# Attention scores moved to another PSUM bank, softmax normalised before the value product, and the per-chunk schedule reordered on PE, ACT, DVE and Pool

A Trainium2 kernel in raw Bass, reviewed for correctness before it was run.

## The reference

~~~python
import numpy as np
import jax
import jax.numpy as jnp
def _softmax(x, axis=-1):
    return jax.nn.softmax(x, axis=axis)
def _gelu(x):
    return jax.nn.gelu(x, approximate=True)
def _silu(x):
    return jax.nn.silu(x)
def _sigmoid(x):
    return jax.nn.sigmoid(x)
def _layernorm(x, axis=-1, eps=1e-05):
    m = jnp.mean(x, axis=axis, keepdims=True)
    v = jnp.var(x, axis=axis, keepdims=True)
    return (x - m) / jnp.sqrt(v + eps)
def _scatter_add(tgt, idx, src, axis=0):
    return tgt.at[idx].add(src)
def _segment_sum(src, seg, n):
    return jax.ops.segment_sum(src, seg, n)
kernel_name = 'mk_audio_tower_d1_tok_aud1d512_r4_2ed2b3'
def setup_inputs(seed: int=0):
    np.random.seed(seed)
    _w = jnp.asarray
    def _rec_inputs():
        import jax
        import jax.numpy as jnp
        _rk = jax.random.key(seed)
        x = -0.00238186 + 1.00146 * jax.random.normal(jax.random.fold_in(_rk, 1), (64, 5000), jnp.float32)
        return x
    x = _rec_inputs()
    def _L0_tok_setup():
        import jax, jax.numpy as jnp
        import numpy as np
        B, E, G, P = (8, 16, 5000, 128)
        MASK_DENSITY = 0.1
        key = jax.random.key(seed)
        k_x, k_w, k_m = jax.random.split(key, 3)
        x = jax.random.normal(k_x, (B, G), dtype=jnp.float32)
        weight = jax.random.normal(k_w, (E, G, P), dtype=jnp.float32) * 0.01
        bias = jnp.zeros((E, P), dtype=jnp.float32)
        mask = (jax.random.uniform(k_m, (G, P)) < MASK_DENSITY).astype(jnp.float32)
        return {'x': x, 'weight': weight, 'bias': bias, 'mask': mask}
    _L0_tok_all = _L0_tok_setup()
    _L0_tok_in = {k: v for k, v in _L0_tok_all.items() if k in ('weight', 'bias', 'mask')}
    del _L0_tok_all
    def _L0_attn_setup():
        import jax, jax.numpy as jnp
        import numpy as np
        D_MODEL = 128
        N_HEADS = 8
        DH = D_MODEL // N_HEADS
        Q_PROJ = D_MODEL // 2
        KV_PROJ = 2 * D_MODEL // 3
        ROPE_DIM = D_MODEL // 8
        R = ROPE_DIM // N_HEADS
        THETA = 10000.0
        EPS = 1e-05
        B, S = (2, 512)
        def layernorm(x, g, b):
            m = jnp.mean(x, axis=-1, keepdims=True)
            v = jnp.var(x, axis=-1, keepdims=True)
            return (x - m) * jax.lax.rsqrt(v + EPS) * g + b
        def rope_cos_sin(seq_len, dtype):
            inv_freq = THETA ** (-jnp.arange(0, R, 2, dtype=jnp.float32) / R)
            ang = jnp.arange(seq_len, dtype=jnp.float32)[:, None] * inv_freq
            cos = jnp.concatenate([jnp.cos(ang), jnp.cos(ang)], axis=-1)
            sin = jnp.concatenate([jnp.sin(ang), jnp.sin(ang)], axis=-1)
            return (cos.astype(dtype), sin.astype(dtype))
        def apply_rope(x, cos, sin):
            x1, x2 = jnp.split(x, 2, axis=-1)
            rot = jnp.concatenate([-x2, x1], axis=-1)
            return x * cos + rot * sin
        def _reference_tuple_inner(x, W_dq, W_uq, W_qr, W_dkv, W_ukv, W_kr, W_o, q_ln_g, q_ln_b, kv_ln_g, kv_ln_b):
            b, s, d = x.shape
            cq = layernorm(x @ W_dq, q_ln_g, q_ln_b)
            Q = (cq @ W_uq).reshape(b, s, N_HEADS, DH).transpose(0, 2, 1, 3)
            Qr = (cq @ W_qr).reshape(b, s, N_HEADS, R).transpose(0, 2, 1, 3)
            cos, sin = rope_cos_sin(s, x.dtype)
            Qr = apply_rope(Qr, cos, sin)
            q = jnp.concatenate([Q, Qr], axis=-1)
            ckv = layernorm(x @ W_dkv, kv_ln_g, kv_ln_b)
            KV = ckv @ W_ukv
            K, V = (KV[..., :D_MODEL], KV[..., D_MODEL:])
            K = K.reshape(b, s, N_HEADS, DH).transpose(0, 2, 1, 3)
            Kr = (x @ W_kr).reshape(b, s, N_HEADS, R).transpose(0, 2, 1, 3)
            Kr = apply_rope(Kr, cos, sin)
            k = jnp.concatenate([K, Kr], axis=-1)
            v = V.reshape(b, s, N_HEADS, DH).transpose(0, 2, 1, 3)
            scale = 1.0 / jnp.sqrt(jnp.asarray(DH + R, x.dtype))
            scores = jnp.einsum('bhqd,bhkd->bhqk', q, k) * scale
            mask = jnp.tril(jnp.ones((s, s), dtype=bool))
            scores = jnp.where(mask, scores, jnp.finfo(scores.dtype).min)
            attn = jax.nn.softmax(scores, axis=-1)
            out = jnp.einsum('bhqk,bhkd->bhqd', attn, v)
            out = out.transpose(0, 2, 1, 3).reshape(b, s, d)
            return (out @ W_o.T, ckv)
        key = jax.random.key(seed)
        ks = jax.random.split(key, 9)
        p = lambda k, shape: 0.01 * jax.random.normal(k, shape, jnp.float32)
        return {'x': jax.random.normal(ks[0], (B, S, D_MODEL), jnp.float32), 'W_dq': p(ks[1], (D_MODEL, Q_PROJ)), 'W_uq': p(ks[2], (Q_PROJ, D_MODEL)), 'W_qr': p(ks[3], (Q_PROJ, ROPE_DIM)), 'W_dkv': p(ks[4], (D_MODEL, KV_PROJ)), 'W_ukv': p(ks[5], (KV_PROJ, 2 * D_MODEL)), 'W_kr': p(ks[6], (D_MODEL, ROPE_DIM)), 'W_o': p(ks[7], (D_MODEL, D_MODEL)), 'q_ln_g': jnp.ones((Q_PROJ,), jnp.float32), 'q_ln_b': jnp.zeros((Q_PROJ,), jnp.float32), 'kv_ln_g': jnp.ones((KV_PROJ,), jnp.float32), 'kv_ln_b': jnp.zeros((KV_PROJ,), jnp.float32)}
    _L0_attn_all = _L0_attn_setup()
    _L0_attn_in = {k: v for k, v in _L0_attn_all.items() if k in ('W_dq', 'W_uq', 'W_qr', 'W_dkv', 'W_ukv', 'W_kr', 'W_o', 'q_ln_g', 'q_ln_b', 'kv_ln_g', 'kv_ln_b')}
    del _L0_attn_all
    def _L0_ffn_setup():
        import jax, jax.numpy as jnp
        import numpy as np
        E = 64
        K = 2
        D = 128
        H = 64
        NSH = 2
        ROUTE_SCALE = 2.5
        CAP = 256
        STD = 0.02
        key = jax.random.key(seed)
        ks = jax.random.split(key, 8)
        x = jax.random.normal(ks[0], (4, 512, D), dtype=jnp.float32)
        gate_w = jax.random.normal(ks[1], (E, D), dtype=jnp.float32) * STD
        w1 = jax.random.normal(ks[2], (E, D, H), dtype=jnp.float32) * STD
        w3 = jax.random.normal(ks[3], (E, D, H), dtype=jnp.float32) * STD
        w2 = jax.random.normal(ks[4], (E, H, D), dtype=jnp.float32) * STD
        sw1 = jax.random.normal(ks[5], (D, H * NSH), dtype=jnp.float32) * STD
        sw3 = jax.random.normal(ks[6], (D, H * NSH), dtype=jnp.float32) * STD
        sw2 = jax.random.normal(ks[7], (H * NSH, D), dtype=jnp.float32) * STD
        return {'x': x, 'gate_w': gate_w, 'w1': w1, 'w3': w3, 'w2': w2, 'sw1': sw1, 'sw3': sw3, 'sw2': sw2}
    _L0_ffn_all = _L0_ffn_setup()
    _L0_ffn_in = {k: v for k, v in _L0_ffn_all.items() if k in ('gate_w', 'w1', 'w3', 'w2', 'sw1', 'sw3', 'sw2')}
    del _L0_ffn_all
    return {'x': x, 'L0_tok_weight': _L0_tok_in['weight'], 'L0_tok_bias': _L0_tok_in['bias'], 'L0_tok_mask': _L0_tok_in['mask'], 'L0_attn_W_dq': _L0_attn_in['W_dq'], 'L0_attn_W_uq': _L0_attn_in['W_uq'], 'L0_attn_W_qr': _L0_attn_in['W_qr'], 'L0_attn_W_dkv': _L0_attn_in['W_dkv'], 'L0_attn_W_ukv': _L0_attn_in['W_ukv'], 'L0_attn_W_kr': _L0_attn_in['W_kr'], 'L0_attn_W_o': _L0_attn_in['W_o'], 'L0_attn_q_ln_g': _L0_attn_in['q_ln_g'], 'L0_attn_q_ln_b': _L0_attn_in['q_ln_b'], 'L0_attn_kv_ln_g': _L0_attn_in['kv_ln_g'], 'L0_attn_kv_ln_b': _L0_attn_in['kv_ln_b'], 'L0_ffn_gate_w': _L0_ffn_in['gate_w'], 'L0_ffn_w1': _L0_ffn_in['w1'], 'L0_ffn_w3': _L0_ffn_in['w3'], 'L0_ffn_w2': _L0_ffn_in['w2'], 'L0_ffn_sw1': _L0_ffn_in['sw1'], 'L0_ffn_sw3': _L0_ffn_in['sw3'], 'L0_ffn_sw2': _L0_ffn_in['sw2']}
def reference(x, L0_tok_weight, L0_tok_bias, L0_tok_mask, L0_attn_W_dq, L0_attn_W_uq, L0_attn_W_qr, L0_attn_W_dkv, L0_attn_W_ukv, L0_attn_W_kr, L0_attn_W_o, L0_attn_q_ln_g, L0_attn_q_ln_b, L0_attn_kv_ln_g, L0_attn_kv_ln_b, L0_ffn_gate_w, L0_ffn_w1, L0_ffn_w3, L0_ffn_w2, L0_ffn_sw1, L0_ffn_sw3, L0_ffn_sw2):
    import jax
    import jax.numpy as jnp
    def _L0_tok_ref(x, weight, bias, mask):
        import jax, jax.numpy as jnp
        import numpy as np
        B, E, G, P = (8, 16, 5000, 128)
        MASK_DENSITY = 0.1
        W = weight * mask[None, :, :]
        out = jnp.einsum('bg,egp->bep', x, W)
        return out + bias[None, :, :]
    def _L0_attn_ref(x, W_dq, W_uq, W_qr, W_dkv, W_ukv, W_kr, W_o, q_ln_g, q_ln_b, kv_ln_g, kv_ln_b):
        import jax, jax.numpy as jnp
        import numpy as np
        D_MODEL = 128
        N_HEADS = 8
        DH = D_MODEL // N_HEADS
        Q_PROJ = D_MODEL // 2
        KV_PROJ = 2 * D_MODEL // 3
        ROPE_DIM = D_MODEL // 8
        R = ROPE_DIM // N_HEADS
        THETA = 10000.0
        EPS = 1e-05
        B, S = (2, 512)
        def layernorm(x, g, b):
            m = jnp.mean(x, axis=-1, keepdims=True)
            v = jnp.var(x, axis=-1, keepdims=True)
            return (x - m) * jax.lax.rsqrt(v + EPS) * g + b
        def rope_cos_sin(seq_len, dtype):
            inv_freq = THETA ** (-jnp.arange(0, R, 2, dtype=jnp.float32) / R)
            ang = jnp.arange(seq_len, dtype=jnp.float32)[:, None] * inv_freq
            cos = jnp.concatenate([jnp.cos(ang), jnp.cos(ang)], axis=-1)
            sin = jnp.concatenate([jnp.sin(ang), jnp.sin(ang)], axis=-1)
            return (cos.astype(dtype), sin.astype(dtype))
        def apply_rope(x, cos, sin):
            x1, x2 = jnp.split(x, 2, axis=-1)
            rot = jnp.concatenate([-x2, x1], axis=-1)
            return x * cos + rot * sin
        def _reference_tuple_inner(x, W_dq, W_uq, W_qr, W_dkv, W_ukv, W_kr, W_o, q_ln_g, q_ln_b, kv_ln_g, kv_ln_b):
            b, s, d = x.shape
            cq = layernorm(x @ W_dq, q_ln_g, q_ln_b)
            Q = (cq @ W_uq).reshape(b, s, N_HEADS, DH).transpose(0, 2, 1, 3)
            Qr = (cq @ W_qr).reshape(b, s, N_HEADS, R).transpose(0, 2, 1, 3)
            cos, sin = rope_cos_sin(s, x.dtype)
            Qr = apply_rope(Qr, cos, sin)
            q = jnp.concatenate([Q, Qr], axis=-1)
            ckv = layernorm(x @ W_dkv, kv_ln_g, kv_ln_b)
            KV = ckv @ W_ukv
            K, V = (KV[..., :D_MODEL], KV[..., D_MODEL:])
            K = K.reshape(b, s, N_HEADS, DH).transpose(0, 2, 1, 3)
            Kr = (x @ W_kr).reshape(b, s, N_HEADS, R).transpose(0, 2, 1, 3)
            Kr = apply_rope(Kr, cos, sin)
            k = jnp.concatenate([K, Kr], axis=-1)
            v = V.reshape(b, s, N_HEADS, DH).transpose(0, 2, 1, 3)
            scale = 1.0 / jnp.sqrt(jnp.asarray(DH + R, x.dtype))
            scores = jnp.einsum('bhqd,bhkd->bhqk', q, k) * scale
            mask = jnp.tril(jnp.ones((s, s), dtype=bool))
            scores = jnp.where(mask, scores, jnp.finfo(scores.dtype).min)
            attn = jax.nn.softmax(scores, axis=-1)
            out = jnp.einsum('bhqk,bhkd->bhqd', attn, v)
            out = out.transpose(0, 2, 1, 3).reshape(b, s, d)
            return (out @ W_o.T, ckv)
        return _reference_tuple_inner(x, W_dq, W_uq, W_qr, W_dkv, W_ukv, W_kr, W_o, q_ln_g, q_ln_b, kv_ln_g, kv_ln_b)[0]
    def _L0_ffn_ref(x, gate_w, w1, w3, w2, sw1, sw3, sw2):
        import jax, jax.numpy as jnp
        import numpy as np
        E = 64
        K = 2
        D = 128
        H = 64
        NSH = 2
        ROUTE_SCALE = 2.5
        CAP = 256
        STD = 0.02
        bs, slen, d = x.shape
        xf = x.reshape(-1, d)
        logits = xf @ gate_w.T
        scores = jax.nn.sigmoid(logits.astype(jnp.float32))
        top_scores, top_idx = jax.lax.top_k(scores, K)
        top_scores = top_scores / (top_scores.sum(-1, keepdims=True) + 1e-20)
        top_scores = top_scores * ROUTE_SCALE
        flat_e = top_idx.reshape(-1)
        x_pairs = jnp.repeat(xf, K, axis=0)
        oh = jax.nn.one_hot(flat_e, E, dtype=jnp.int32)
        pos = jnp.take_along_axis(jnp.cumsum(oh, axis=0), flat_e[:, None], axis=1)[:, 0] - 1
        buf = jnp.zeros((E, CAP, d), dtype=xf.dtype).at[flat_e, pos].set(x_pairs, mode='drop')
        h = jax.nn.silu(jnp.einsum('ecd,edh->ech', buf, w1)) * jnp.einsum('ecd,edh->ech', buf, w3)
        y = jnp.einsum('ech,ehd->ecd', h, w2)
        valid = (pos < CAP)[:, None]
        y_pairs = jnp.where(valid, y[flat_e, jnp.minimum(pos, CAP - 1)], 0.0)
        routed = (y_pairs.reshape(-1, K, d) * top_scores[..., None].astype(xf.dtype)).sum(axis=1)
        shared = jax.nn.silu(xf @ sw1) * (xf @ sw3) @ sw2
        return (shared + routed).reshape(bs, slen, d)
    h = _L0_tok_ref(x, L0_tok_weight, L0_tok_bias, L0_tok_mask)
    h = h + _L0_attn_ref(_layernorm(h, axis=-1), L0_attn_W_dq, L0_attn_W_uq, L0_attn_W_qr, L0_attn_W_dkv, L0_attn_W_ukv, L0_attn_W_kr, L0_attn_W_o, L0_attn_q_ln_g, L0_attn_q_ln_b, L0_attn_kv_ln_g, L0_attn_kv_ln_b)
    h = h + _L0_ffn_ref(_layernorm(h, axis=-1), L0_ffn_gate_w, L0_ffn_w1, L0_ffn_w3, L0_ffn_w2, L0_ffn_sw1, L0_ffn_sw3, L0_ffn_sw2)
    return h
_drawn_inputs = setup_inputs
def setup_inputs(seed=0):
    import zlib
    import numpy as np
    out = dict(_drawn_inputs(seed))
    spreads = {'L0_tok_bias': (0.0, 0.1),
     'L0_attn_q_ln_g': (1.0, 0.6),
     'L0_attn_q_ln_b': (0.0, 2.0),
     'L0_attn_kv_ln_g': (1.0, 0.6),
     'L0_attn_kv_ln_b': (0.0, 0.8)}
    factors = {'L0_attn_W_dq': 57.432,
     'L0_attn_W_uq': 200.0,
     'L0_attn_W_qr': 60.746,
     'L0_attn_W_kr': 61.065}
    for name, (base, spread) in spreads.items():
        noise = np.random.default_rng([zlib.crc32(name.encode()), seed]).standard_normal(out[name].shape)
        drawn = base * np.exp(spread * noise) if base else spread * noise
        out[name] = jnp.asarray(drawn.astype(out[name].dtype))
    for name, factor in factors.items():
        out[name] = (out[name] * factor).astype(out[name].dtype)
    return out
~~~

## The kernel before

This version passed the check below.

Parts that the change does not touch are left out, as marked.

~~~python
import math
from contextlib import ExitStack
from itertools import islice
import numpy as np
import concourse.bass as bass
from concourse import mybir
ALU = mybir.AluOpType
ACT = mybir.ActivationFunctionType
AX = mybir.AxisListType
F32 = mybir.dt.float32
BF16 = mybir.dt.bfloat16
U32 = mybir.dt.uint32
I32 = mybir.dt.int32
P = 128
B, S, G, D = 64, 16, 5000, 128
NCH = 2 * B * (S // 2) // P
GC = G // P
GREM = G - GC * P
UC = GC // 3
UNITS = 6
RING = 2 * UNITS
NH, DH, R = 8, 16, 2
DK = DH + R
QP, KVP, RD = D // 2, 2 * D // 3, D // 8
E, H = 64, 64
SLOTS, SLOTS2 = 64, 32
NCH1 = 5
DIRECT = NCH - 2
ROWS = (E * SLOTS, E * SLOTS2)
PAIRS = E // 2
PG = 4
GROUPS1, GROUPS = ROWS[0] // (PG * P), sum(ROWS) // (PG * P)
ROUTE_SCALE = 2.5
CAP = 256
GATHERED_EARLY = 4
WREM = 16
LEAD = 3
TURNED_O, ATTENDED, TURNED_QK, PROJECTED, VALUED, TURNED_XF, GATED, RANKED, TURNED_XN = 0, 1, 2, 4, 6, 4, 5, 6, 10
STORED_FIRST = 6
SCATTERED = {4: (0,), 5: (1,), 6: (2, 3), 7: (4,)}
HELD = 4
EPS = 1e-5
NEG = -3.0e38
SCALE = 1.0 / math.sqrt(DK)
FAR = 100000.0
C_ID, C_IOTA, C_COS, C_SIN, C_PAR, C_W = 0, 128, 192, 208, 224, 226
C_QKV = 2 * P
M_BEFORE, M_UPTO, M_SAME, M_W = 0, P, 2 * P, 3 * P
def EXPERTS(g):
    slots = SLOTS if g < GROUPS1 else SLOTS2
    count = PG * P // slots
    return (g if g < GROUPS1 else g - GROUPS1) * count, count, slots
def X_BANK(i):
    return (0, 3, 4, 6, 0)[i]
def T_BANK(g):
    return 2 if g < GROUPS1 else (0, 2)[g % 2]
def U_BANK(g):
    return 5 if g == 1 else 1 if g < GROUPS1 else (1, 5)[g % 2]
def M_BANK(g):
    return 4 if g < GROUPS1 else (3, 4)[g % 2]
def Y_BANK(g):
    return 7 if g < GROUPS1 else (7, 6)[g % 2]
def S_BANK(i):
    return ((1, 5, 7), (0, 2, 3))[i]
def A_BANK(j):
    return {NCH - 2: 0, NCH - 1: 5}.get(j, 6)
def MASK_BANK(t):
    return (5, 7, 2)[t]
def SPLIT(t):
    return HELD + (2, 2, 4)[t]
def QUARTER(t, n):
    edges = (0, HELD, SPLIT(t), 10, UC)
    return edges[n], edges[n + 1]
def MID_TILE(g):
    return 4 if g == GROUPS1 - 1 else g % 2 + (0 if g < GROUPS1 else 2)
def shape_constants():
    c = np.zeros((P, C_W), np.float32)
    c[:, C_ID:C_ID + P] = np.eye(P)
    c[:, C_IOTA:C_IOTA + E] = np.arange(E)
    c[:, C_COS:C_COS + S] = np.cos(np.arange(S))
    c[:, C_SIN:C_SIN + S] = np.sin(np.arange(S))
    c[:, C_PAR:C_PAR + 2] = np.arange(P)[:, None] // SLOTS == np.arange(2)[None]
    return c
def order_masks():
    half, batch = np.arange(P) // B, np.arange(P) % B
    m = np.zeros((P, M_W), np.float32)
    m[:, M_BEFORE:M_BEFORE + P] = batch[:, None] < batch[None, :]
    m[:, M_UPTO:M_UPTO + P] = batch[:, None] <= batch[None, :]
    m[:, M_SAME:M_SAME + P] = batch[:, None] * 2 + half[:, None] < batch[None, :] * 2 + half[None, :]
    return m
def tower_kernel(nc, x, tok_w, tok_b, tok_mask, W_dq, W_uq, W_qr, W_dkv, W_ukv, W_kr, W_o,
                 q_ln_g, q_ln_b, kv_ln_g, kv_ln_b, gate_w, w1, w3, w2, sw1, sw3, sw2, consts, masks, out):
    with ExitStack() as ctx:
        def sb(name, shape, dt=F32):
            return ctx.enter_context(nc.sbuf_tensor(name, shape, dt))
        def sem(name):
            return ctx.enter_context(nc.semaphore(name))
        xs_dram, ys_dram = ([nc.dram_tensor(f"expert_{name}_{r + 1}", (ROWS[r], D), F32, kind="Internal").ap()
                             for r in range(2)] for name in ("inputs", "outputs"))
        bank = [ctx.enter_context(nc.psum_tensor(f"bank{i}", [P, 512], F32)) for i in range(8)]
# ... lines 101 to 152 left out
        def ring_view(a, n):
            return ring[:, a:a + n]
        xs = ring_view(0, sum(ROWS) * D // P).rearrange("p (i d) -> p i d", d=D)
        ys = ring_view(6144, sum(ROWS) * D // P).rearrange("p (i d) -> p i d", d=D)
# ... lines 157 to 164 left out
        hm = [mask[:, a:a + 512].rearrange("p (i d) -> p i d", d=D) for a in (0, 512, 1024, 1536, 4096)]
        gt = [mask[:, 3072 + 512 * i:3584 + 512 * i].rearrange("p (i h) -> p i h", h=2 * H) for i in range(2)]
        xst = w13[0:B].rearrange("p e a h -> p (e a h)")[:, 0:G]
        zeros = w13[:].rearrange("p e a h -> p (e a h)")[:, 6144:8192]
        wo, gw, mrem = hres[:, NCH - 1, :], hres[:, NCH - 2, :], hres[:, NCH - 3, :]
        xn = qkn[:, 0:D]
        rjunk = prod[:, 0:2 * E].rearrange("p (k e) -> p k e", k=2)
        m_in = ring_view(0, M_W)
        m_bf = ring_view(512, M_W // 2).bitcast(BF16)
        sel_bf = ring_view(1024, NCH * E // 2).bitcast(BF16).rearrange("p (j e) -> p j e", e=E)
        pick = ring_view(1536, E)
        gates = ring_view(2048, NCH * E).rearrange("p (j e) -> p j e", e=E)
        f_sil = ring_view(3072, 2 * H).rearrange("p (a h) -> p a h", h=H)
        f_mid = ring_view(3328, 2 * H)
        f_midT = ring_view(3584, P)
        def far(j):
            return bank[A_BANK(j)][:, 2 * P:2 * P + 2]
        def raw(j):
            return bank[A_BANK(j)][:, 0:(2 * j + 2) * NH]
        def o_raw(j):
            return bank[A_BANK(j)][:, P:P + D]
        more = [bank[1][:, 0:2 * D], bank[1][:, 2 * D:4 * D], bank[4][:]]
        query = bank[3][:, C_QKV:C_QKV + D].rearrange("p (h d) -> p h d", d=DH)
        query_rope = bank[3][:, C_QKV + D:C_QKV + D + RD].rearrange("p (r h) -> p h r", r=R)
        ident = cst[:, C_ID:C_ID + P]
        iota = cst[:, C_IOTA:C_IOTA + E]
        s_x, s_cst, s_rem, s_mrem = sem("x_in"), sem("cst_in"), sem("rem_in"), sem("mrem_in")
        s_pw, s_qw, s_tw, s_sw = sem("proj_w_in"), sem("qkv_w_in"), sem("turned_w_in"), sem("shared_w_in")
        s_mask = [sem(f"mask_in{t}") for t in range(3)]
        s_ring = [sem(f"ring_in{i}") for i in range(RING)]
        s_w13, s_w2 = sem("w13_in"), sem("w2_in")
        s_xs = [sem(f"xs_in{i}") for i in range(GROUPS // 2)]
        s_ones, s_onesx, s_ltri, s_zsrc, s_zero = (sem("ones_set"), sem("ones_row_set"), sem("ltri_set"),
                                                   sem("zero_source"), [sem("slots_zeroed_1"), sem("slots_zeroed_2")])
        s_xTp, s_xTs, s_wTp, s_wT, s_rope = (sem("x_transposed"), sem("xT_copied"), sem("w_transposed"),
                                             sem("wT_copied"), sem("rope_turned"))
        s_masked, s_pmask, s_remm, s_tok = sem("piece_masked"), sem("unit_masked_pool"), sem("rem_masked"), sem("third_summed")
        s_held = sem("mask_held")
        s_hres = sem("h_kept")
        s_var_h, s_var_qk, s_var_h2 = sem("variance_h"), sem("variance_qk"), sem("variance_h2")
# ... lines 205 to 209 left out
        s_prod, s_v = sem("keys_times_query"), sem("values")
        s_sc, s_p, s_o, s_oT, s_oTs, s_att = (sem("scores"), sem("probs"), sem("heads"), sem("o_transposed"),
                                              sem("oT_copied"), sem("attended"))
        s_xf, s_xfT, s_xfTs, s_gate = sem("xf"), sem("xf_transposed"), sem("xfT_copied"), sem("gate_logits")
# ... lines 214 to 241 left out
        def _(sp):
# ... lines 243 to 290 left out
            sp.wait_ge(s_tok, 3 * (NCH - 1))
            sp.wait_ge(s_scat[0], 16 * 2 * NCH1)
            for i in range(GROUPS1 // 2):
                load_slots(0, i)
# ... lines 295 to 299 left out
            for g in range(STORED_FIRST):
                store_group(g)
            sp.wait_ge(s_scat[1], 16 * 2 * (NCH - NCH1))
            for i in range(GROUPS1 // 2, GROUPS // 2):
                load_slots(1, i)
# ... lines 305 to 323 left out
        def _(pool):
# ... lines 325 to 333 left out
            pieces = iter([(j, q) for j in range(NCH) for q in range(UNITS)])
            def mask_pieces(n):
                for j, q in islice(pieces, n):
                    pool.wait_ge(s_ring[(j % 2) * UNITS + q], 16 * (j // 2 + 1))
# ... lines 338 to 340 left out
                    pool.tensor_tensor(unit(j, q, SPLIT(q // 2), UC), unit(j, q, SPLIT(q // 2), UC), mask[:, (m + SPLIT(q // 2)) * D:(m + UC) * D],
                                       ALU.mult).then_inc(s_pmask, 1)
            def root_h(j):
                root(s_var_h, j + 1, 0, 1, s_rstd_h)
            def root_qk(j):
                root(s_var_qk, j + 1, 1, 3, s_rstd_qk)
            def root_h2(j):
                root(s_var_h2, j + 1, 3, 4, s_rstd_h2)
            def scatter(j):
                if j == 0:
                    pool.wait_ge(s_zero[0], 32)
                if j == NCH1:
                    pool.wait_ge(s_zero[1], 16)
                pool.wait_ge(s_slot, j + 1)
                for k in range(2):
                    pool.indirect_dma_start(
                        out=xs_dram[j // NCH1], out_offset=bass.IndirectOffsetOnAxis(ap=s_idx[:, j, k:k + 1], axis=0),
                        in_=xf[:, j, :], in_offset=None, bounds_check=ROWS[j // NCH1] - 1, oob_is_err=False).then_inc(s_scat[j // NCH1], 16)
            for c in range(NCH):
                a, b, d = c - 1, c - 2, c - 3
                mask_pieces(1)
                if b >= 0:
                    root_qk(b)
                mask_pieces(1)
                if d >= 0:
                    root_h2(d)
                mask_pieces(1)
                if a >= 0:
                    root_h(a)
                mask_pieces(3)
                for j in SCATTERED.get(c, ()):
                    scatter(j)
            def mid(g):
                pool.wait_ge(s_sil, g + 1)
                if g >= 2:
                    pool.wait_ge(s_t2, g - 1)
                pool.tensor_tensor(hm[g % 2].rearrange("p i (a h) -> p i a h", a=2),
                                   sil[g % 2].rearrange("p i (a h) -> p i a h", a=1).to_broadcast([P, PG, 2, H]),
                                   gt[g % 2].rearrange("p i (a h) -> p i a h", a=2), ALU.mult).then_inc(s_hm, 1)
            pool.wait_ge(s_held, 4)
            pool.wait_ge(s_masked, 6)
            pool.wait_ge(s_pmask, UNITS * NCH)
            for i in (4, 2, 3):
                pool.memset(hm[i], 0.0).then_inc(s_hmz, 1)
            root_qk(NCH - 2)
            root_h(NCH - 1)
            root_qk(NCH - 1)
            root_h2(NCH - 3)
            mid(0)
            mid(1)
            mid(2)
            root_h2(NCH - 2)
            mid(3)
            scatter(NCH - 3)
            root_h2(NCH - 1)
            mid(4)
            scatter(NCH - 2)
            mid(5)
            scatter(NCH - 1)
            mid(6)
            def gather(j):
                r = j // NCH1
                for k in range(2):
                    pool.indirect_dma_start(
# ... lines 405 to 411 left out
            pool.wait_ge(s_ys, GROUPS)
            for j in range(GATHERED_EARLY, NCH1):
                gather(j)
            pool.wait_ge(s_yout[1], 16 * (GROUPS - GROUPS1))
            for j in range(NCH1, NCH):
                gather(j)
        @block.scalar
        def _(act):
            act.dma_start(cst[:], consts).then_inc(s_cst, 16)
            def hold_mask(t):
                act.wait_ge(s_mask[t], 16)
                act.copy(bank[MASK_BANK(t)][:], mask[:, t * UC * D:(t * UC + HELD) * D]).then_inc(s_held, 1)
            hold_mask(0)
            hold_mask(1)
# ... lines 426 to 465 left out
            def heads_k(j):
# ... lines 467 to 472 left out
                act.copy(kcat[:, 2 * j:2 * j + 2, :, 0:DH],
                         bank[3][:, 0:2 * D].rearrange("p (a h d) -> p a h d", a=2, d=DH)).then_inc(s_kv, 1)
            def heads_v(j):
                act.wait_ge(s_v, j + 1)
                act.copy(vcat[:, :, 2 * j:2 * j + 2].rearrange("p f a -> p a f"),
                         bank[3][:, 0:2 * D].rearrange("p (a f) -> p a f", a=2)).then_inc(s_kv, 1)
            def probs(j):
                n = 2 * j + 2
                act.wait_ge(s_sc, j + 1)
                act.activation(raw(j), sc[:, 0:n * NH], ACT.Exp, scale=SCALE).then_inc(s_p, 1)
            def copy_oT(j):
                act.wait_ge(s_oT, j + 1)
                act.copy(oT[:], bank[A_BANK(j)][:, 0:P]).then_inc(s_oTs, 1)
            def copy_xfT(j):
                act.wait_ge(s_xfT, j + 1)
                act.copy(xfT[:, P * j:P * j + P], bank[A_BANK(j)][:, 256:384]).then_inc(s_xfTs, 1)
            for c in range(NCH):
                a, b, d = c - 1, c - 2, c - 3
# ... lines 491 to 493 left out
                    act.wait_ge(s_wTp, 1)
                    act.copy(woT[:], bank[6][:, 0:D]).then_inc(s_wT, 1)
                    act.copy(gwT[:], bank[6][:, D:D + E]).then_inc(s_wT, 1)
                if a >= 0:
                    keep_h(a)
                if c == 3:
                    act.wait_ge(s_zsrc, 1)
                    for i in range(2):
                        act.dma_start(xs_dram[0].rearrange("(p r) d -> p (r d)", p=P)[:, 2048 * i:2048 * (i + 1)],
                                      zeros).then_inc(s_zero[0], 16)
                if c == 5:
                    act.dma_start(xs_dram[1].rearrange("(p r) d -> p (r d)", p=P), zeros).then_inc(s_zero[1], 16)
                if d >= 0:
                    copy_oT(d)
                if b >= 0:
                    turned_qk(b)
                if d >= 0:
                    norm_xf(d)
                    copy_xfT(d)
                if b >= 0:
                    heads_k(b)
                    heads_v(b)
                if a >= 0:
                    norm_h(a)
                    copy_xnT(a)
                if b >= 0:
                    probs(b)
            def copy_xsT(g):
                act.wait_ge(s_t1, g + 1)
                if g >= 2:
                    act.wait_ge(s_m1, g - 1)
                act.copy(xsT[g % 2], bank[T_BANK(g)][:]).then_inc(s_xsT, 1)
            def silu(g):
                act.wait_ge(s_m1, g + 1)
                if g >= 2:
                    act.wait_ge(s_hm, g - 1)
                both = bank[U_BANK(g)][:].rearrange("p (i f) -> p i f", f=2 * H)
                if g < GROUPS1 - 1:
                    for par in range(2):
                        act.activation(gt[g % 2][:, :, H * par:H * par + H], both[:, :, H:2 * H], ACT.Identity,
                                       scale=cst[:, C_PAR + par:C_PAR + par + 1])
# ... lines 535 to 632 left out
        def _(pe):
# ... lines 634 to 703 left out
            def turn_o(j):
                pe.wait_ge(s_o, j + 1)
                if 1 <= j < NCH - 2:
                    pe.wait_ge(s_slot, j)
                pe.transpose(bank[A_BANK(j)][:, 0:P], o[:], ident).then_inc(s_oT, 1)
            def attend(j):
                pe.wait_ge(s_oTs, j + 1)
                pe.matmul(bank[A_BANK(j)][:, P:P + D], oT[:], woT[:], start=True, stop=True).then_inc(s_att, 1)
            def turn_xf(j):
                pe.wait_ge(s_xf, j + 1)
                pe.transpose(bank[A_BANK(j)][:, 256:384], xf[:, j, :], ident).then_inc(s_xfT, 1)
            def gate(j):
                pe.wait_ge(s_xfTs, j + 1)
                pe.matmul(bank[A_BANK(j)][:, 384:384 + E], xfT[:, P * j:P * j + P], gwT[:], start=True, stop=True).then_inc(s_gate, 1)
            def rank_tokens(j):
                pe.wait_ge(s_sel, j + 1)
# ... lines 720 to 725 left out
            for c in range(NCH):
# ... lines 727 to 737 left out
                for n in range(12):
                    if n == TURNED_O and d >= 0:
                        turn_o(d)
                    if n == ATTENDED and d >= 0:
                        attend(d)
                    if n == TURNED_QK and b >= 0:
                        turn_qk(b)
                    if n == PROJECTED and b >= 0:
                        qkv(b)
                    if n == VALUED and b >= 0:
                        values(b)
                    if n == TURNED_XF and d >= 0:
                        turn_xf(d)
                    if n == GATED and d >= 0:
                        gate(d)
                    if n == RANKED and d >= 0:
                        rank_tokens(d)
                    if n == TURNED_XN and a >= 0:
                        turn_xn(a)
                    sum_genes(c, n)
                if a >= 0:
                    project(a)
            def turn_xs(g):
                if g % 2 == 0:
                    pe.wait_ge(s_xs[g // 2], 16)
                if g >= 1:
                    pe.wait_ge(s_xsT, g if g <= GROUPS1 else g - 1)
                for i in range(PG):
                    last = pe.transpose(bank[T_BANK(g)][:, i * P:(i + 1) * P], xs[:, PG * g + i, :], ident)
                last.then_inc(s_t1, 1)
            def up(g):
                first, count, slots = EXPERTS(g)
                pe.wait_ge(s_xsT, g + 1)
                if g == 0:
                    pe.wait_ge(s_w13, 32)
                if g == GROUPS1 + 1:
                    pe.wait_ge(s_slot, NCH)
                if 2 <= g <= GROUPS1:
                    pe.wait_ge(s_sil, g)
                if g >= GROUPS1:
                    pe.wait_ge(s_hm, g - 1 if g > GROUPS1 else g)
                for l in range(count):
                    row, tile = l * slots % P, l * slots // P
                    last = pe.matmul(bank[U_BANK(g)][row:row + slots, tile * P:(tile + 1) * P],
                                     xsT[g % 2][:, l * slots:(l + 1) * slots],
                                     w13[:, first + l].rearrange("p a h -> p (a h)"), start=True, stop=True)
                last.then_inc(s_m1, 1)
            def turn_mid(g):
                pe.wait_ge(s_hm, g + 1)
                if g >= 1:
                    pe.wait_ge(s_hT, g if g <= GROUPS1 else g - 1)
                if g == GROUPS1:
                    pe.wait_ge(s_kv, 2 * NCH)
                for i in range(PG):
                    last = pe.transpose(bank[M_BANK(g)][:, i * P:(i + 1) * P], hm[MID_TILE(g)][:, i, :], ident)
                last.then_inc(s_t2, 1)
            def down(g):
# ... lines 795 to 798 left out
                if g >= 1:
                    pe.wait_ge(s_ys, g if g <= GROUPS1 else g - 1)
                if g == GROUPS1 + 1:
                    pe.wait_ge(s_flag, 1)
# ... lines 803 to 919 left out
        def _(dve):
            chain = [0]
            def mark(ins):
                chain[0] += 1
                ins.then_inc(s_dve, 1)
            def marked():
                dve.wait_ge(s_dve, chain[0])
            def then(ins):
                mark(ins)
                marked()
            dve.memset(ones[:], 1.0).then_inc(s_ones, 1)
            dve.memset(xrem[0:GREM + 1, :], 1.0).then_inc(s_onesx, 1)
            def turn_rope():
                dve.wait_ge(s_cst, 16)
                dve.wait_ge(s_pw, 64)
                for n, w, wr in ((P, wkr, 0), (QP, wqr, 1)):
# ... lines 936 to 948 left out
                    dve.tensor_tensor(w[0:n, :, 0, :], w[0:n, :, 0, :], tmp, ALU.subtract)
                    dve.tensor_tensor(w[0:n, :, 1, :], w[0:n, :, 1, :], tmp2, ALU.add).then_inc(s_rope, 1)
            pieces = iter([(j, t, held) for j in range(NCH) for t in range(3) for held in (1, 0)])
            def mask_pieces(n):
                for j, t, held in islice(pieces, n):
                    a, b = (0, HELD) if held else (HELD, SPLIT(t))
# ... lines 955 to 966 left out
                    dve.tensor_tensor(both(j, t, a, b), both(j, t, a, b),
                                      m.rearrange("p (u f) -> p u f", u=1).to_broadcast([P, 2, (b - a) * D]),
                                      ALU.mult).then_inc(s_masked, 1)
            def aggregate(a, b, s_var):
                for i in range(a, b):
                    mark(dve.bn_aggr(mv[:, i, :], stats[:, i, :]))
                marked()
                if i in (0, 3):
                    dve.tensor_scalar(shift[:, i // 3:i // 3 + 1], mv[:, i, 0:1], -1.0, None, ALU.mult)
                dve.tensor_scalar(mv[:, a:b, 1], mv[:, a:b, 1], EPS, None, ALU.add).then_inc(s_var, 1)
            def norm(out, v, i):
                return dve.tensor_scalar(out, v, mv[:, i, 0:1], rstd[:, i:i + 1], ALU.subtract, ALU.mult)
            def over_keys(q, n):
                return q.rearrange("p (a h) d -> p a h d", a=1).to_broadcast([P, n, NH, q.shape[2]])
            def scores(j):
                n, f = 2 * j + 2, NH * DK
                dve.wait_ge(s_kv, 2 * j + 2 if j < DIRECT else 2 * j + 1)
                keys, pr = kcat[:, 0:n], prod[:, 0:n * f].rearrange("p (s h d) -> p s h d", h=NH, d=DK)
                if j < DIRECT:
                    main, turned = query, query_rope
                else:
                    main, turned = qcat[:, :, 0:DH], qcat[:, :, DH:DK]
                mark(dve.tensor_tensor(pr[:, :, :, 0:DH], keys[:, :, :, 0:DH], over_keys(main, n), ALU.mult))
                dve.tensor_tensor(pr[:, :, :, DH:DK], keys[:, :, :, DH:DK], over_keys(turned, n), ALU.mult).then_inc(s_prod, 1)
                dve.wait_ge(s_prod, j + 1)
                marked()
                if j == NCH - 1:
                    dve.wait_ge(s_sil, 2)
                then(dve.tensor_reduce(raw(j).rearrange("p (h s) -> p s h", h=NH),
                                       prod[:, 0:n * f].rearrange("p (s h d) -> p s h d", h=NH, d=DK), AX.X, ALU.add))
                then(dve.memset(raw(j)[0:64].rearrange("p (h s) -> p h s", h=NH)[:, :, n - 1:n], NEG))
            def less_max(j):
                n = 2 * j + 2
                sv = raw(j).rearrange("p (h s) -> p h s", h=NH)
                then(dve.tensor_reduce(mx[:, 0, :], sv, AX.X, ALU.max))
                dve.tensor_tensor(sc[:, 0:n * NH].rearrange("p (h s) -> p h s", h=NH), sv,
                                  mx[:, 0, :].rearrange("p (h a) -> p h a", a=1).to_broadcast([P, NH, n]),
                                  ALU.subtract).then_inc(s_sc, 1)
            def weigh_values(j):
                n = 2 * j + 2
                dve.wait_ge(s_p, j + 1)
                dve.wait_ge(s_kv, 2 * j + 2)
                mark(dve.tensor_reduce(mx[:, 1, :], raw(j).rearrange("p (h s) -> p h s", h=NH), AX.X, ALU.add))
                then(dve.tensor_tensor(prod[:, 0:n * D].rearrange("p (h d s) -> p h d s", d=DH, s=n),
                                       vcat[:, :, 0:n].rearrange("p (h d) s -> p h d s", d=DH),
                                       raw(j).rearrange("p (h a s) -> p h a s", h=NH, a=1).to_broadcast([P, NH, DH, n]),
                                       ALU.mult))
                mark(dve.reciprocal(mx[:, 2, :], mx[:, 1, :]))
            def sum_heads(j):
                n = 2 * j + 2
                then(dve.tensor_reduce(o_raw(j), prod[:, 0:n * D].rearrange("p (f s) -> p f s", f=D), AX.X, ALU.add))
                dve.tensor_tensor(o[:].rearrange("p (h d) -> p h d", d=DH), o_raw(j).rearrange("p (h d) -> p h d", d=DH),
                                  mx[:, 2, :].rearrange("p (h a) -> p h a", a=1).to_broadcast([P, NH, DH]), ALU.mult).then_inc(s_o, 1)
            def heads(j):
                weigh_values(j)
                sum_heads(j)
            def stats_h(j):
                dve.wait_ge(s_hres, j + 1)
                then(dve.bn_stats(stats[:, 0, :], hres[:, j, :]))
                aggregate(0, 1, s_var_h)
            def stats_qk(j):
                dve.wait_ge(s_proj, j + 1)
                mark(dve.bn_stats(stats[:, 1, :], bank[3][:, C_QKV:C_QKV + QP]))
                mark(dve.bn_stats(stats[:, 2, :], bank[3][:, C_QKV + QP:C_QKV + QP + KVP]))
                marked()
                aggregate(1, 3, s_var_qk)
            def norm_qk(j):
                dve.wait_ge(s_rstd_qk, j + 1)
                norm(qkn[:, 0:QP], bank[3][:, C_QKV:C_QKV + QP], 1)
                norm(qkn[:, QP:], bank[3][:, C_QKV + QP:C_QKV + QP + KVP], 2).then_inc(s_qkn, 1)
            def add_attended(j):
                dve.wait_ge(s_att, j + 1)
                then(dve.tensor_tensor(hres[:, j, :], hres[:, j, :], bank[A_BANK(j)][:, P:P + D], ALU.add))
                then(dve.bn_stats(stats[:, 3, :], hres[:, j, :]))
                aggregate(3, 4, s_var_h2)
            def choose(j):
                dve.wait_ge(s_gate, j + 1)
                logits = bank[A_BANK(j)][:, 384:384 + E]
                then(dve.max(top[:, j, :], logits))
                dve.tensor_scalar(msel[:, j], logits, top[:, j, 1:2], None, ALU.is_ge).then_inc(s_sel, 1)
                dve.max_index(topi[:, j, :], top[:, j, :], logits).then_inc(s_top, 1)
            def place(j):
                dve.wait_ge(s_rank, j + 1)
                dve.wait_ge(s_top, j + 1)
                for k in range(2):
                    mark(dve.scalar_tensor_tensor(rjunk[:, k], iota, topi[:, j, k:k + 1], bank[A_BANK(j)][:, 448:448 + E],
                                                  ALU.is_equal, ALU.mult, accum_out=rank[:, k:k + 1]))
                marked()
                slots = float(SLOTS if j < NCH1 else SLOTS2)
                for k in range(2):
                    mark(dve.tensor_scalar(slot[:, j, k:k + 1], topi[:, j, k:k + 1], slots, rank[:, k:k + 1], ALU.mult, ALU.add))
                mark(dve.tensor_scalar(far(j), rank[:], slots, FAR, ALU.is_ge, ALU.mult))
                marked()
                dve.tensor_tensor(s_idx[:, j, :], slot[:, j, :], far(j), ALU.add).then_inc(s_slot, 1)
            def gather_slots(r, first, last):
                dve.tensor_scalar(g_idx[:, first:last], slot[:, first:last], float(ROWS[r] - 1), None, ALU.min).then_inc(s_gidx, 1)
            mask_pieces(LEAD)
            for c in range(NCH):
                a, b, d = c - 1, c - 2, c - 3
                if b >= 0:
                    stats_qk(b)
                mask_pieces(1)
                if c == 1:
                    turn_rope()
                mask_pieces(1)
                if b >= 0:
                    norm_qk(b)
                if d >= 0:
                    add_attended(d)
                if a >= 0:
                    stats_h(a)
                mask_pieces(1)
                if c == 0:
                    dve.wait_ge(s_rem, 32)
                    dve.wait_ge(s_mrem, 16)
                    dve.tensor_tensor(wrem[0:GREM], wrem[0:GREM],
                                      mrem[0:GREM, :].rearrange("p (a n) -> p a n", a=1).to_broadcast([GREM, S, D]),
                                      ALU.mult).then_inc(s_remm, 1)
                mask_pieces(1)
                if d >= 0:
                    choose(d)
                mask_pieces(1)
                if d >= 0:
                    place(d)
                if b >= 0:
                    scores(b)
                mask_pieces(1)
                if b >= 0:
                    less_max(b)
                if b >= 0 and c < NCH - 1:
                    heads(b)
            def shared_mid(i):
                dve.wait_ge(s_ssil, i + 1)
                if i == 1:
                    dve.wait_ge(s_sh2, 1)
                dve.tensor_tensor(shs, ssil, bank[S_BANK(i)[1]][:], ALU.mult).then_inc(s_shs, 1)
            def add_shared(i):
                dve.wait_ge(s_sh2, i + 1)
                hv = hres[:, 4 * i:4 * i + 4, :].rearrange("p j d -> p (j d)")
                dve.tensor_tensor(hv, hv, bank[S_BANK(i)[2]][:], ALU.add).then_inc(s_shared, 1)
            def mid(g):
                slots = EXPERTS(g)[2]
                dve.wait_ge(s_sil, g + 1)
                dve.wait_ge(s_t2, g - 1)
                dve.wait_ge(s_hm, g)
                for r in range(P // slots):
                    rows, half = slice(slots * r, slots * (r + 1)), r % 2 * H
                    last = dve.tensor_tensor(hm[MID_TILE(g)][rows, :, half:half + H], sil[g % 2][rows],
                                             bank[U_BANK(g)][rows].rearrange("p (i f) -> p i f", f=2 * H)[:, :, H:2 * H], ALU.mult)
                last.then_inc(s_hm, 1)
            def weights(first, last):
                n = slice(first, last)
                dve.wait_ge(s_exp, 1 if first == 0 else 2)
                then(dve.tensor_scalar(ew[:, 1, n], ew[:, 0, n], 1.0, None, ALU.add))
                then(dve.reciprocal(ew[:, 2, n], ew[:, 1, n]))
                then(dve.scalar_tensor_tensor(ew[:, 0, n, 0], ew[:, 2, n, 0], 1e-20, ew[:, 2, n, 1], ALU.add, ALU.add))
                then(dve.reciprocal(ew[:, 0, n, 1], ew[:, 0, n, 0]))
                for i in range(2):
                    mark(dve.scalar_tensor_tensor(wts[:, n, i], ew[:, 2, n, i], ROUTE_SCALE, ew[:, 0, n, 1], ALU.mult, ALU.mult))
                marked()
            def combine(j):
                dve.wait_ge(s_yg[j], 32)
                dve.wait_ge(s_shared, j // 4 + 1)
                then(dve.scalar_tensor_tensor(fin[:, j, :], yg[:, 2 * j, :], wts[:, j, 0:1], hres[:, j, :], ALU.mult, ALU.add))
                dve.scalar_tensor_tensor(fin[:, j, :], yg[:, 2 * j + 1, :], wts[:, j, 1:2], fin[:, j, :],
                                         ALU.mult, ALU.add).then_inc(s_fin, 1)
            j, k, l = NCH - 3, NCH - 2, NCH - 1
            stats_qk(k)
# ... lines 1135 to 1177 left out
            with dve.If(full == 1):
                dve.wait_ge(s_fm, 16)
                mark(dve.tensor_copy(m_bf, m_in))
                for j in range(NCH):
                    then(dve.tensor_scalar(pick, iota, topi[:, j, 0:1], None, ALU.is_equal))
                    dve.scalar_tensor_tensor(sel_bf[:, j, :], iota, topi[:, j, 1:2], pick, ALU.is_equal, ALU.add).then_inc(s_fsel, 1)
                    dve.wait_ge(s_fsel, j + 1)
                for j in range(NCH):
# ... lines 1186 to 1193 left out
                    dve.wait_ge(s_fpos, j + 1)
                    dve.scalar_tensor_tensor(gates[:, j, :], bank[6][:, 0:E], float(CAP), pick, ALU.is_lt, ALU.mult).then_inc(s_fgate, 1)
                dve.wait_ge(s_out, 16 * NCH)
                dve.wait_ge(s_fgate, NCH)
                dve.tensor_copy(fin[:], hres[:]).then_inc(s_facc, 1)
                with dve.Fori(0, PAIRS) as i:
                    for j in range(NCH):
                        dve.wait_ge(s_fsil, i * NCH + (j + 1))
                        dve.tensor_tensor(f_mid.rearrange("p (a h) -> p a h", h=H), f_sil,
                                          bank[0][:, 0:4 * H].rearrange("p (a f) -> p a f", a=2)[:, :, H:2 * H],
                                          ALU.mult).then_inc(s_fg, 1)
                        dve.wait_ge(s_fg, i * NCH + (j + 1))
                        gj = gates[:, j, bass.ds(i * 2, 2)].rearrange("p (a b) -> p a b", b=1)
                        dve.tensor_tensor(f_mid.rearrange("p (a h) -> p a h", h=H), f_mid.rearrange("p (a h) -> p a h", h=H),
                                          gj.to_broadcast([P, 2, H]), ALU.mult).then_inc(s_fmid, 1)
                        dve.wait_ge(s_f2, i * NCH + (j + 1))
                        dve.tensor_tensor(fin[:, j, :], fin[:, j, :], bank[2][:, 0:D], ALU.add).then_inc(s_facc, 1)
_INS = ['x', 'L0_tok_weight', 'L0_tok_bias', 'L0_tok_mask', 'L0_attn_W_dq', 'L0_attn_W_uq', 'L0_attn_W_qr', 'L0_attn_W_dkv',
        'L0_attn_W_ukv', 'L0_attn_W_kr', 'L0_attn_W_o', 'L0_attn_q_ln_g', 'L0_attn_q_ln_b', 'L0_attn_kv_ln_g',
        'L0_attn_kv_ln_b', 'L0_ffn_gate_w', 'L0_ffn_w1', 'L0_ffn_w3', 'L0_ffn_w2', 'L0_ffn_sw1', 'L0_ffn_sw3', 'L0_ffn_sw2']
_OUTS = [((B, S, D), 'float32')]
def kernel(**inputs):
# ... lines 1216 to 1221 left out
    for name in _INS:
        a = _np.ascontiguousarray(inputs[name])
        arrays[f"in_{name}_dram"] = a
        args.append(nc.dram_tensor(f"in_{name}_dram", a.shape, _mybir.dt.from_np(a.dtype), kind="ExternalInput").ap())
    for name, c in (("consts_dram", shape_constants()), ("masks_dram", order_masks())):
        arrays[name] = c
        args.append(nc.dram_tensor(name, c.shape, _mybir.dt.from_np(c.dtype), kind="ExternalInput").ap())
    for i, (shape, dtype) in enumerate(_OUTS):
        dt = _mybir.dt.from_np(_np.dtype(dtype))
        args.append(nc.dram_tensor(f"out_{i}_dram", shape, dt, kind="ExternalOutput").ap())
# ... lines 1232 to 1236 left out
~~~

## The change

The raw scores of chunks 0 to 5 move from bank 6 into the last quarter of bank 1, which is freed by holding one mask block fewer for the second third. Bank 6 then serves only the chunk three behind, so its transposes, gate and rank no longer contend with the scores. Probabilities are normalised in place before they meet the values, which removes the scratch head sum and one operation over it. Choosing and placing experts, the scatters and the PE slots are shifted so that engines wait less on each other.

~~~diff
--- before.py
+++ after.py
@@ -34,11 +34,11 @@
 CAP = 256
 GATHERED_EARLY = 4
 WREM = 16
 LEAD = 3
-TURNED_O, ATTENDED, TURNED_QK, PROJECTED, VALUED, TURNED_XF, GATED, RANKED, TURNED_XN = 0, 1, 2, 4, 6, 4, 5, 6, 10
+TURNED_O, ATTENDED, TURNED_QK, PROJECTED, VALUED, TURNED_XF, GATED, RANKED, TURNED_XN = 2, 3, 2, 4, 5, 5, 7, 11, 9
 STORED_FIRST = 6
-SCATTERED = {4: (0,), 5: (1,), 6: (2, 3), 7: (4,)}
+SCATTERED = {5: (0, 1), 6: (2,), 7: (3,)}
 HELD = 4
 EPS = 1e-5
 NEG = -3.0e38
 SCALE = 1.0 / math.sqrt(DK)
@@ -66,9 +66,9 @@
     return {NCH - 2: 0, NCH - 1: 5}.get(j, 6)
 def MASK_BANK(t):
     return (5, 7, 2)[t]
 def SPLIT(t):
-    return HELD + (2, 2, 4)[t]
+    return HELD + (2, 1, 4)[t]
 def QUARTER(t, n):
     edges = (0, HELD, SPLIT(t), 10, UC)
     return edges[n], edges[n + 1]
 def MID_TILE(g):
@@ -179,12 +179,11 @@
         f_midT = ring_view(3584, P)
         def far(j):
             return bank[A_BANK(j)][:, 2 * P:2 * P + 2]
         def raw(j):
-            return bank[A_BANK(j)][:, 0:(2 * j + 2) * NH]
-        def o_raw(j):
-            return bank[A_BANK(j)][:, P:P + D]
-        more = [bank[1][:, 0:2 * D], bank[1][:, 2 * D:4 * D], bank[4][:]]
+            a = 3 * D if j < NCH - 2 else 0
+            return bank[1 if j < NCH - 2 else A_BANK(j)][:, a:a + (2 * j + 2) * NH]
+        more = [bank[1][:, 0:2 * D], bank[1][:, 2 * D:3 * D], bank[4][:]]
         query = bank[3][:, C_QKV:C_QKV + D].rearrange("p (h d) -> p h d", d=DH)
         query_rope = bank[3][:, C_QKV + D:C_QKV + D + RD].rearrange("p (r h) -> p h r", r=R)
         ident = cst[:, C_ID:C_ID + P]
         iota = cst[:, C_IOTA:C_IOTA + E]
@@ -366,11 +365,12 @@
                     root_h2(d)
                 mask_pieces(1)
                 if a >= 0:
                     root_h(a)
-                mask_pieces(3)
+                mask_pieces(1)
                 for j in SCATTERED.get(c, ()):
                     scatter(j)
+                mask_pieces(2)
             def mid(g):
                 pool.wait_ge(s_sil, g + 1)
                 if g >= 2:
                     pool.wait_ge(s_t2, g - 1)
@@ -381,8 +381,9 @@
             pool.wait_ge(s_masked, 6)
             pool.wait_ge(s_pmask, UNITS * NCH)
             for i in (4, 2, 3):
                 pool.memset(hm[i], 0.0).then_inc(s_hmz, 1)
+            scatter(NCH1 - 1)
             root_qk(NCH - 2)
             root_h(NCH - 1)
             root_qk(NCH - 1)
             root_h2(NCH - 3)
@@ -508,12 +509,13 @@
                 if b >= 0:
                     turned_qk(b)
                 if d >= 0:
                     norm_xf(d)
-                    copy_xfT(d)
                 if b >= 0:
                     heads_k(b)
                     heads_v(b)
+                if d >= 0:
+                    copy_xfT(d)
                 if a >= 0:
                     norm_h(a)
                     copy_xnT(a)
                 if b >= 0:
@@ -769,8 +771,9 @@
                 first, count, slots = EXPERTS(g)
                 pe.wait_ge(s_xsT, g + 1)
                 if g == 0:
                     pe.wait_ge(s_w13, 32)
+                    pe.wait_ge(s_o, NCH - 2)
                 if g == GROUPS1 + 1:
                     pe.wait_ge(s_slot, NCH)
                 if 2 <= g <= GROUPS1:
                     pe.wait_ge(s_sil, g)
@@ -1005,19 +1008,19 @@
             def weigh_values(j):
                 n = 2 * j + 2
                 dve.wait_ge(s_p, j + 1)
                 dve.wait_ge(s_kv, 2 * j + 2)
-                mark(dve.tensor_reduce(mx[:, 1, :], raw(j).rearrange("p (h s) -> p h s", h=NH), AX.X, ALU.add))
+                pv = raw(j).rearrange("p (h s) -> p h s", h=NH)
+                then(dve.tensor_reduce(mx[:, 1, :], pv, AX.X, ALU.add))
+                then(dve.reciprocal(mx[:, 2, :], mx[:, 1, :]))
+                then(dve.tensor_tensor(pv, pv, mx[:, 2, :].rearrange("p (h a) -> p h a", a=1).to_broadcast([P, NH, n]), ALU.mult))
                 then(dve.tensor_tensor(prod[:, 0:n * D].rearrange("p (h d s) -> p h d s", d=DH, s=n),
                                        vcat[:, :, 0:n].rearrange("p (h d) s -> p h d s", d=DH),
                                        raw(j).rearrange("p (h a s) -> p h a s", h=NH, a=1).to_broadcast([P, NH, DH, n]),
                                        ALU.mult))
-                mark(dve.reciprocal(mx[:, 2, :], mx[:, 1, :]))
             def sum_heads(j):
                 n = 2 * j + 2
-                then(dve.tensor_reduce(o_raw(j), prod[:, 0:n * D].rearrange("p (f s) -> p f s", f=D), AX.X, ALU.add))
-                dve.tensor_tensor(o[:].rearrange("p (h d) -> p h d", d=DH), o_raw(j).rearrange("p (h d) -> p h d", d=DH),
-                                  mx[:, 2, :].rearrange("p (h a) -> p h a", a=1).to_broadcast([P, NH, DH]), ALU.mult).then_inc(s_o, 1)
+                dve.tensor_reduce(o[:], prod[:, 0:n * D].rearrange("p (f s) -> p f s", f=D), AX.X, ALU.add).then_inc(s_o, 1)
             def heads(j):
                 weigh_values(j)
                 sum_heads(j)
             def stats_h(j):
@@ -1081,21 +1084,20 @@
                     dve.wait_ge(s_mrem, 16)
                     dve.tensor_tensor(wrem[0:GREM], wrem[0:GREM],
                                       mrem[0:GREM, :].rearrange("p (a n) -> p a n", a=1).to_broadcast([GREM, S, D]),
                                       ALU.mult).then_inc(s_remm, 1)
-                mask_pieces(1)
-                if d >= 0:
-                    choose(d)
-                mask_pieces(1)
-                if d >= 0:
-                    place(d)
+                mask_pieces(2)
                 if b >= 0:
                     scores(b)
                 mask_pieces(1)
                 if b >= 0:
                     less_max(b)
+                if d >= 0:
+                    choose(d)
                 if b >= 0 and c < NCH - 1:
                     heads(b)
+                if d >= 0:
+                    place(d)
             def shared_mid(i):
                 dve.wait_ge(s_ssil, i + 1)
                 if i == 1:
                     dve.wait_ge(s_sh2, 1)
~~~

## The check

The check is the build for the chip, then a run in the instruction-level simulator with its race detector on. The run must end, and the outputs must be finite and agree with the reference within bounds. The ways it can end:

A. it passes
B. a data race: two accesses to the same memory (SBUF, PSUM or DRAM) that nothing orders, a PSUM bank conflict among them
C. a semaphore race: a wait that different increments can meet, or an increment or clear that is not ordered with a wait and can change what the wait sees
D. deadlock or hang: instructions wait on each other for ever, whether the build finds the cycle, the simulator stops, or the run times out
E. NaN or inf turns up in an output or on the way
F. wrong values: finite, but they differ from the reference by more than the check allows
G. a read of memory that was never written or still holds another tile's data, or an access out of bounds
H. the build refuses the kernel: no space, an operand or instruction that the hardware rules do not allow, or a check of the builder such as low-precision accumulation
I. the chip stops the program with an error

## The review, before the run

**Sizes.** NCH = 8. `raw(j)` for j ≤ 5 spans columns 384 to at most 480 of bank 1. `more[1]` is now 128 columns, matching `SPLIT(1)` = 5, and Pool takes blocks 5 to 12. DVE still issues 3 + 6 pieces per trip, capped at 48, and Pool issues 6 per trip. These are safe.

**Bank 1, DVE against ACT.** `probs(b)` writes it after `s_sc`. All earlier mask reads on DVE precede that increment. Until `weigh_values` waits for `s_p`, DVE runs only `choose(d)` on bank 6, plus, on the last trip, work on other banks. Safe.

**Bank 1, PE.** `up(0)` now waits for `s_o` ≥ 6, the increment of `sum_heads(5)`, which comes after the last use of `raw(5)`. The tail order is not shown. Nothing visible that `heads(5)` needs comes after `up(0)`.

**Bank 6.** Each step is ordered:
- `turn_o(d)` waits for `s_slot` ≥ d, so `place(d-1)` is finished with it.
- `attend` follows `s_oTs`.
- `turn_xf` follows `s_xf`, hence `add_attended`.
- `gate` follows `s_xfTs`, and `rank_tokens` follows `s_sel` and `s_top`.

**Deadlock.**
- `rank_tokens(d)` at n = 11 needs `choose(d)`, which needs `less_max(b)`, which needs `values(b)` at n = 5.
- `place(d)` needs n = 11, hence Pool units 4 and 5 of trip c.
- The scatters ahead of those units need slots placed in trip c-1 or earlier (5: 0 and 1; 6: 2; 7: 3). `scatter(4)` follows the loop.
- ACT's `copy_xfT` comes after `heads_v`, and PE issues `values` before `turn_xf` in slot 5.

No cycle found.

**Numerics.** Dividing the probabilities before the weighted sum is equivalent. Each new DVE operation has at most one PSUM tensor input. The chain through `mx`, `pv` and `prod` uses `then`, so its read-after-write pairs are waited for.

**`o`.** `sum_heads(b)` overwrites it after `add_attended(d)` waited for `s_att`, which follows `turn_o(d)`. Safe.

**`prod`, the place that deserves least trust.** `rjunk = prod[:, 0:2 * E]` is the first 128 columns of the attention scratch.

In the old code `sum_heads` read `prod` inside `then(...)`, so DVE waited for the reduction before anything else. `place` also ran before `scores` and ended its `rjunk` writes with `marked()`. Both directions were covered.

Now the reduction is `dve.tensor_reduce(o[:], prod[:, 0:n * D]...).then_inc(s_o, 1)`, with no DVE wait after it. The next DVE work in trips 3 to 6 is `place(d)`, which writes `rjunk`. At c = 3 the reduction reads `prod[:, 0:512]` and `place(0)` writes `prod[:, 0:128]`.

The waits in between are `s_rank` and `s_top`:
- `s_top` was incremented by `choose(d)`, before `heads(b)`.
- `s_rank` comes from PE after `s_sel`, also from `choose(d)`. PE does not wait for `s_o` of chunk b until slot 2 of the next trip.

Neither covers the reduction, so this is a write after read on one engine with no semaphore between.

Engine order alone does not appear to be enough here. The kernel waits for the same hazard elsewhere: `dve.wait_ge(s_fsel, j + 1)` protects only the reuse of `pick`. Pool waits on its own `s_pmask` before it clears `hm`, which overlays the mask that it read. The Trainium skill's "VectorE: DVE Perf Modes" page likewise denies that the drain between DVE operations makes same-engine read-after-write safe. It does not settle write after read. If the detector accepts queue order for that case, the values come out right and the version passes.

**Hidden tail.** It may also put a `prod` writer straight after `sum_heads`, which would be the same hazard. An earlier PE write to bank 1 from the shared expert, S_BANK(0), cannot be excluded.

A 0.20, B 0.68, C 0.02, D 0.05, E 0.01, F 0.02, G 0.01, H 0.01, I 0.00

Forecast: B

## The result

The version failed with a data race.

~~~text
RaceCondition: Single-core race (core 0)
WRITE(prod) without proper synchronization with prior op READ(prod) which is DVE instruction #98, but this WRITE is only synchronized with DVE instructions through #97.
Prior Instruction I-2856 : DVE TensorReduce wait:S[vector_chain]>=42 out=[dt.float32@o_set:[[128, 128], [1, 128]]] in=[dt.float32@prod_set:[[2304, 128], [4, 128], [1, 4]]] op=AluOpType.add axis=AxisListType.X  update:S[heads]++1
Current Instruction I-2859 : DVE TensorScalarPtr wait:S[top2]>=1 out=[dt.float32@prod_set:[[2304, 128], [1, 64]], dt.float32@rank_set:[[2, 128], [1, 1]]] in=[dt.float32@cst_set+128:[[226, 128], [1, 64]], dt.uint32@topi_set:[[64, 128], [1, 1]], dt.float32@bank6_set+448:[[512, 128], [1, 64]]] op0=AluOpType.is_equal reverse0=False op1=AluOpType.mult reverse1=False apply_transpose=False is_tensor_scalar_addr=False is_scalar_tensor_tensor=True is_tensor_tensor_scan=False negate_second_output=False  update:S[vector_chain]++1
~~~

## Why

Two DVE instructions share the first columns of `prod`, and no wait orders the later write after the earlier read. `rjunk = prod[:, 0:2 * E]` places the scratch of `place` in columns 0 to 127 of the attention product buffer.

The message identifies the pair.

- **The prior instruction** is the reduction in `sum_heads`. Its input pattern `[4, 128], [1, 4]` means n = 4. Since n = 2j + 2, this is j = 1, so b = 1 and c = 3. It reads columns 0 to 511 and updates only `heads`, which is `s_o`.
- **The current instruction** writes 64 columns from the start of `prod`. It reads `topi` at offset 0, writes `rank` at offset 0 as its accumulator output, and waits for `top2` to reach 1. That is the first `scalar_tensor_tensor` of `place(0)`, with k = 0. Trip c = 3 is the first with d = 0, so this is the first trip in which `place` follows `heads`.

The order on DVE in that trip is `choose(0)`, `heads(1)`, `place(0)`. `weigh_values` ends with a `then` on the product. The reduction carries the matching wait, `S[vector_chain]>=42`. The message says that the write is synchronised with DVE through #97 and that the reduction is #98. By that reading #97 is the product, which is an inference from code order.

After the reduction, `place` waits only for `s_rank` and `s_top`. `s_top` comes from `choose(0)`, before `heads(1)`. `s_rank` comes from PE, after the `s_sel` of that same `choose(0)`. Neither says that #98 has finished.

Two edits combine.

- `sum_heads` lost its `then`. The old reduction into `o_raw` was marked and waited for. The new one has only `.then_inc(s_o, 1)`.
- `place(d)` moved from before `scores(b)` to after `heads(b)`.

By the printed code, either edit alone leaves this pair ordered. With `place` in its old position, the next trip's `stats_qk` issues marks and calls `marked()` before anything writes `prod`. With `then` kept, DVE would wait for the reduction before `place` begins.

Trips 4 to 6 hold the same gap. Trip 7 does not, because `heads` is skipped there. The reduction in `scores(5)`, the last read of `prod` before `place(4)`, is inside a `then`.

No repair is shown. A small one, not run, is a line `dve.wait_ge(s_o, j + 1)` after the reduction in `sum_heads`. The reduction of chunk j is increment j + 1 of `s_o`, so the wait is met exactly when that read is done. This orders the two accesses and does not merely silence the check. Placing the wait at the head of `place(d)` as `s_o` ≥ d + 2 would be wrong for trip 7. `place(4)` would then wait for six head sums, and only five have been issued. A separate buffer for `rjunk` would also remove the overlap, but whether space exists is not shown.

The move of `raw` to bank 1, the smaller `SPLIT(1)`, the PE slots and the scatter order play no part in this message. The run stops at this race, so it does not settle whether those parts, or the tail left out above, are free of faults.

## On a chip

Harm on a chip is not established. The Trainium skill's "VectorE: DVE Perf Modes" page reports stale data for a same-engine read after a write with no semaphore between, and says that an instruction not held can start before the earlier one has finished. It measures no write after read like this one, so a corrupted head sum is possible but not shown.

## The review in hindsight

The forecast was B, and the review named the exact pair: the unwaited reduction over `prod` and the `rjunk` write in `place(d)`, first met at c = 3 with `place(0)`. The deciding step was to follow the alias `rjunk = prod[:, 0:2 * E]`. The review then listed what the old order had guaranteed in each direction and tested each remaining wait, `s_rank` and `s_top`, against the reduction. It found that both originate in `choose(d)`, before `heads(b)`.

It left open whether queue order suffices for a write after read on one engine. It argued from the kernel's own waits, such as `dve.wait_ge(s_fsel, j + 1)`, that it does not. The tool's phrase "only synchronized with DVE instructions through #97" bears that out. No real flaw is seen in the reasoning.

## What to carry to other kernels

When a wait on an instruction is dropped because its result is now guarded by another semaphore, check its inputs as well: the old wait may also have protected the buffer it reads. When a block is moved in the schedule, list its scratch buffers with all their aliases and name the wait that covers the last reader ahead of its new place. This race detector does not accept program order on one DVE queue as ordering a write after a read. Waits met by increments issued before that read do not cover it either.
